# A change to a kernel

A Trainium2 kernel in Tile. Each change is traced through the code before it is run; then its result is given, and at the end why.

## The inputs

From the reference program:

~~~python
kernel_name = 'mk_adj_seq_d2_adj_512_4fa527'
~~~

The reference program's inputs, by name, type and shape:

~~~text
x: float32 [2708, 512]
adj: int32 [2708, 2708]
L0_gnn_Wq: float32 [512, 512]
L0_gnn_bq: float32 [512]
L0_gnn_Wk: float32 [512, 512]
L0_gnn_bk: float32 [512]
L0_gnn_Wv: float32 [512, 512]
L0_gnn_bv: float32 [512]
L0_gnn_Wo: float32 [512, 512]
L0_gnn_bo: float32 [512]
L0_gnn_W1: float32 [2048, 512]
L0_gnn_b1: float32 [2048]
L0_gnn_W2: float32 [512, 2048]
L0_gnn_b2: float32 [512]
L0_gnn_ln1_g: float32 [512]
L0_gnn_ln1_b: float32 [512]
L0_gnn_ln2_g: float32 [512]
L0_gnn_ln2_b: float32 [512]
L1_gnn_Wq: float32 [512, 512]
L1_gnn_bq: float32 [512]
L1_gnn_Wk: float32 [512, 512]
L1_gnn_bk: float32 [512]
L1_gnn_Wv: float32 [512, 512]
L1_gnn_bv: float32 [512]
L1_gnn_Wo: float32 [512, 512]
L1_gnn_bo: float32 [512]
L1_gnn_W1: float32 [2048, 512]
L1_gnn_b1: float32 [2048]
L1_gnn_W2: float32 [512, 2048]
L1_gnn_b2: float32 [512]
L1_gnn_ln1_g: float32 [512]
L1_gnn_ln1_b: float32 [512]
L1_gnn_ln2_g: float32 [512]
L1_gnn_ln2_b: float32 [512]
~~~

## The kernel

This version passes the check below. Parts that the changes do not touch are left out, as marked.

~~~python
from contextlib import ExitStack
import concourse.bass as bass
import concourse.tile as tile
from concourse import mybir
from concourse.masks import make_identity
from concourse._compat import with_exitstack
F32 = mybir.dt.float32
I32 = mybir.dt.int32
U16 = mybir.dt.uint16
BF16 = mybir.dt.bfloat16
AF = mybir.ActivationFunctionType
ALU = mybir.AluOpType
AX = mybir.AxisListType
PSUM = bass.MemoryType.PSUM
DRAM = bass.MemoryType.DRAM
P = 128
DM = 512
NH = 8
DK = DM // NH
FF = 2048
NC = DM // P
NP = NH // 2
NFC = FF // P
TB = 512
KB = 512
EPS = 1e-5
NEG = -1.0e9
LOWEST = -3.0e38
SAFE = 60.0
LIST = 24
SEG = 247
CAPS = (22, 14, 13, 12, 12, 11, 11, 10, 10, 9, 9, 9, 9, 8, 8, 8, 7, 7, 7, 6, 5, 3)
# ... lines 33 to 42 stand in the diff
    N = x.shape[0]
    NT = (N + P - 1) // P
    NKB = (N + KB - 1) // KB
    blocks = [(b, min(TB, N - b)) for b in range(0, N, TB)]
    const = ctx.enter_context(tc.tile_pool(name="const", bufs=1))
    big = ctx.enter_context(tc.tile_pool(name="big", bufs=1))
    dram = ctx.enter_context(tc.tile_pool(name="dram", bufs=1, space=DRAM))
    ident = const.tile([P, P], F32, name="ident")
    make_identity(nc, ident)
    mhalf = const.tile([P, 1], F32, name="mhalf")
    nc.gpsimd.memset(mhalf, -0.5)
    qT_d = dram.tile([DM, N], F32, name="qT_d")
    cT_d = dram.tile([DM, N], F32, name="cT_d")
    x1_d = dram.tile([N, DM], F32, name="x1_d")
    x1T_d = dram.tile([DM, N], F32, name="x1T_d")
    def chunked(ap):
        return ap.rearrange("(c p) n -> p c n", p=P)
    def spread(pool, vec, name):
        t = pool.tile([P, DM], F32, name=name)
        nc.sync.dma_start(out=t, in_=vec.to_broadcast([P, DM]))
        return t
    def project(w, srcT):
        kT = big.tile([P, NP, N], F32, tag="kT", name="kT")
        v = big.tile([P, NT, DM], F32, tag="v", name="v")
        with tc.tile_pool(name="pw", bufs=1) as pw, tc.tile_pool(
            name="px", bufs=3
        ) as px, tc.tile_pool(name="pp", bufs=4, space=PSUM) as pp:
            xs = {}
            def load(i):
                b, bw = blocks[i]
                xs[i] = px.tile([P, NC, TB], F32, tag="xg", name="xg")
                nc.sync.dma_start(out=xs[i][:, :, :bw], in_=chunked(srcT)[:, :, b : b + bw])
# ... lines 75 to 79 left out
            bk = pw.tile([P, NC], F32, name="bk")
            nc.sync.dma_start(out=bk, in_=w["bk"])
            bq = pw.tile([P, NC], F32, name="bq")
# ... lines 83 to 89 left out
                    ps = pp.tile([P, TB], F32, tag="ps", name="ps")
# ... lines 91 to 101 left out
                qs = px.tile([P, NC, TB], F32, tag="qs", name="qs", bufs=2)
                for m in range(NC):
                    ps = pp.tile([P, TB], F32, tag="ps", name="ps")
# ... lines 105 to 118 left out
                    ps = pp.tile([P, TB], F32, tag="ps", name="ps")
# ... lines 120 to 129 left out
    def attend(kT, v):
        with tc.tile_pool(name="aq", bufs=2) as aq, tc.tile_pool(
            name="am", bufs=2
        ) as am, tc.tile_pool(name="asc", bufs=4) as asc, tc.tile_pool(
            name="apt", bufs=6
        ) as apt, tc.tile_pool(name="asm", bufs=4) as asm, tc.tile_pool(
            name="ps_s", bufs=2, space=PSUM
        ) as ps_s, tc.tile_pool(name="ps_t", bufs=2, space=PSUM) as ps_t, tc.tile_pool(
# ... lines 138 to 144 left out
                aj = am.tile([P, N], I32, tag="aj", name="aj", bufs=1)
# ... lines 146 to 148 left out
                dg = asm.tile([P, P], F32, tag="dg", name="dg", bufs=1)
# ... lines 150 to 163 left out
                    ps = ps_s.tile([P, 2, KB], F32, tag="ps", name="ps")
# ... lines 165 to 252 left out
            def finish(t, j, s, rb, ct):
                weigh(t, j, s, rb, ct)
                if j == NP - 1:
                    q0, r = t * P, min(P, N - t * P)
                    nc.gpsimd.dma_start(out=chunked(cT_d)[:, :, q0 : q0 + r], in_=ct[:, :, :r])
# ... lines 258 to 269 left out
    def feed_forward(w, src, dst, dstT):
        w1 = big.tile([P, NC, FF], F32, tag="kT", name="w1")
        w2 = big.tile([P, NFC, DM], F32, tag="v", name="w2")
        with tc.tile_pool(name="fw", bufs=1) as fw, tc.tile_pool(
            name="fx", bufs=2
        ) as fx, tc.tile_pool(name="fh", bufs=NFC) as fh, tc.tile_pool(
            name="fs", bufs=4
        ) as fs, tc.tile_pool(name="ps_o", bufs=2, space=PSUM) as ps_o, tc.tile_pool(
            name="ps_t", bufs=2, space=PSUM
        ) as ps_t, tc.tile_pool(name="ps_f", bufs=3, space=PSUM) as ps_f:
# ... lines 280 to 287 left out
            def load(i):
                b, bw = blocks[i]
                cg = fx.tile([P, NC, TB], F32, tag="cg", name="cg")
                nc.sync.dma_start(out=cg[:, :, :bw], in_=chunked(cT_d)[:, :, b : b + bw])
                xs = []
                for t0 in range(0, bw, P):
                    r = min(P, bw - t0)
                    xt = fs.tile([P, DM], F32, tag="xt", name="xt", bufs=6)
                    nc.sync.dma_start(out=xt[:r], in_=src[b + t0 : b + t0 + r, :])
                    nc.gpsimd.tensor_tensor(xt[:r], xt[:r], bo[:r], ALU.add)
                    xs.append(xt)
                inputs[i] = (cg, xs)
# ... lines 300 to 397 left out
            hs = after_attention(0)
            hT = turn(0, hs)
            for i in range(len(blocks)):
# ... lines 401 to 405 left out
                if more:
                    hT = turn(i + 1, hs_next)
                finish(i, hs, fts)
                if more:
                    hs = hs_next
    for n, w in enumerate(layers):
        last = n == len(layers) - 1
        kT, v = project(w, xT if n == 0 else x1T_d)
        attend(kT, v)
        feed_forward(w, x if n == 0 else x1_d, out if last else x1_d, None if last else x1T_d)
@with_exitstack
def by_edges(ctx: ExitStack, tc: tile.TileContext, x, xT, adj, layers, out, good):
    nc = tc.nc
    N = x.shape[0]
    NT = (N + P - 1) // P
    LW = N - (NT - 1) * P
    NL = len(layers)
    assert len(CAPS) == NT and max(CAPS) < LIST
    by_hand = (mybir.EngineType.PE, mybir.EngineType.Activation, mybir.EngineType.SP)
    ctx.enter_context(tc.manual_schedule(engines=set(by_hand)))
    const = ctx.enter_context(tc.tile_pool(name="const", bufs=1))
    dram = ctx.enter_context(tc.tile_pool(name="dram", bufs=1, space=DRAM))
# ... lines 428 to 436 stand in the diff
    nc.gpsimd.memset(ones, 1.0)
    mhalf = const.tile([P, 1], F32, name="mhalf")
    nc.gpsimd.memset(mhalf, -0.5)
    idx = const.tile([P, NT, LIST], I32, name="idx")
    minus = const.tile([P, NT, LIST], F32, name="minus")
    ident_i = const.tile([P, NT], I32, name="ident_i")
    flags = const.tile([P, 4 + NL], F32, name="flags")
    nc.vector.memset(flags, 1.0)
    kv_d = [dram.tile([N, 2 * DM], F32, name=f"kv_d{n}") for n in range(NL)]
    q_d = [dram.tile([N, DM], F32, name=f"q_d{n}") for n in range(NL)]
    q_own = dram.tile([N, DM], F32, name="q_own")
    zT_d = [None] + [dram.tile([NT, P, NC, P], F32, name=f"zT_d{n}") for n in range(1, NL)]
    xb_d = [None] + [dram.tile([N, DM], F32, name=f"xb_d{n}") for n in range(1, NL)]
    rec_d = dram.tile([N, 32], F32, name="rec_d")
    def chunked(ap):
        return ap.rearrange("(c p) n -> p c n", p=P)
    def matrix(w, name, tag):
        src = chunked(w[name])
        t = wts.tile([P, src.shape[1], src.shape[2]], F32, tag=tag, name=tag)
        k = max(1, src.shape[1] // 4)
        for c in range(0, src.shape[1], k):
            nc.sync.dma_start(out=t[:, c : c + k, :], in_=src[:, c : c + k, :])
        return t
    def row(w, name, tag=None):
        t = rows.tile([P, DM], F32, tag=tag or name, name=name)
        nc.sync.dma_start(out=t, in_=w[name].to_broadcast([P, DM]))
        return t
    def given_column(w, name):
        t = small.tile([P, NC], F32, tag=name, name=name, bufs=1)
        nc.sync.dma_start(out=t, in_=w[name])
# ... lines 467 to 739 stand in the diff
        nc.sync.dma_start(out=q_own[g * P : g * P + r, :], in_=xr[:r])
    def checked():
        longer = small.tile([P, NT], F32, tag="longer", name="longer", bufs=1)
        for g in range(NT):
            nc.gpsimd.tensor_copy(longer[:, g : g + 1], minus[:, g, CAPS[g] : CAPS[g] + 1])
        most = small.tile([P, 1], F32, tag="most", name="most", bufs=1)
        nc.vector.tensor_reduce(most, longer, AX.X, ALU.max)
        nc.vector.tensor_scalar(flags[:, 1:2], most, 0.0, None, ALU.is_lt)
        least = small.tile([P, 2], F32, tag="least", name="least", bufs=1)
        nc.vector.memset(least, 0.0)
        nc.vector.tensor_reduce(least[:, 0:1], minus[:, : NT - 1, 0], AX.X, ALU.min)
        nc.vector.tensor_copy(least[:LW, 1:2], minus[:LW, NT - 1, 0:1])
        nc.vector.tensor_scalar(flags[:, 2:4], least, 0.0, None, ALU.is_equal)
    def fetch(n, to, table, g):
        r = size(g)
        if n == 0:
            gather(to[:r], table, ident_i[:r, g : g + 1])
        else:
            nc.sync.dma_start(out=to[:r], in_=table[g * P : g * P + r, :])
    def gather(to, table, s):
        nc.gpsimd.indirect_dma_start(
            out=to,
            out_offset=None,
            in_=table[:, :],
            in_offset=bass.IndirectOffsetOnAxis(ap=s, axis=0),
            bounds_check=N - 1,
            oob_is_err=False,
        )
    def asked(n, g):
        r = size(g)
        q = at.tile([P, DM], F32, tag="q", name="q", bufs=2)
        if n == 0 and g not in blocks[0] + blocks[1]:
            gather(q[:r], q_d[0], ident_i[:r, g : g + 1])
        else:
# ... lines 774 to 780 stand in the diff
        chunks = [(a, b - a) for a, b in zip(cuts, cuts[1:])]
        sc = at.tile([P, LIST, NH], F32, tag="sc", name="sc", bufs=2)
        p = at.tile([P, LIST, NH], F32, tag="p", name="p", bufs=2)
        acc = at.tile([P, SLOTS, DM], F32, tag="acc", name="acc", bufs=2)
        def load(s0, c):
            kv = at.tile([P, SLOTS, 2 * DM], F32, tag="kv", name="kv", bufs=KVB)
            for s in range(s0, s0 + c):
                gather(kv[:r, s - s0, :], kv_d[n], idx[:r, g, s : s + 1])
            return kv
        def weights(kv, s0, c):
            nc.vector.tensor_tensor(
                kv[:r, :c, :DM],
                kv[:r, :c, :DM],
                q[:r].unsqueeze(1).to_broadcast([r, c, DM]),
                ALU.mult,
            )
            nc.vector.tensor_reduce(
                sc[:r, s0 : s0 + c, :],
                kv[:r, :c, :DM].rearrange("p s (h d) -> p s h d", d=DK),
                AX.X,
                ALU.add,
            )
        def weigh(kv, s0, c):
# ... lines 804 to 808 left out
            for i in range(1, c):
                for h in range(NH):
                    hd = slice(h * DK, (h + 1) * DK)
                    nc.scalar.activation(
# ... lines 813 to 815 left out
                        scale=p[:r, s0 + i, h : h + 1],
# ... lines 817 to 828 left out
        before = None
# ... lines 830 to 859 left out
        got[g] = cx
# ... lines 861 to 885 left out
    class Layer:
        def __init__(self, n, w):
            self.n, self.w, self.w1, self.w2 = n, w, [], []
        def load_first(self):
            w = self.w
            self.wo = matrix(w, "Wo", "wo")
            self.bv = column(w, "bv")
            if self.n == 0:
                self.bo = row(w, "bo")
            self.g1 = row(w, "ln1_g")
            self.nb2 = column(w, "b2")
            nc.vector.tensor_scalar(self.nb2, self.nb2, -1.0, None, ALU.mult)
            self.b1 = small.tile([P, NFC], F32, tag="b1", name="b1", bufs=1)
            nc.sync.dma_start(out=self.b1, in_=w["b1"])
        def load_w1(self, j):
            t = wts.tile([P, NC, 2 * P], F32, tag=f"w1_{j}", name="w1")
            nc.sync.dma_start(
                out=t, in_=chunked(self.w["W1"])[:, :, 2 * P * j : 2 * P * (j + 1)]
            )
            self.w1.append(t)
        def load_w2(self, j):
            t = wts.tile([P, 2, DM], F32, tag=f"w2_{j}", name="w2")
            nc.sync.dma_start(out=t, in_=chunked(self.w["W2"])[:, 2 * j : 2 * j + 2, :])
            self.w2.append(t)
        def load_second(self, temp):
            w = self.w
            def sum_of(one, tag, other):
                t, u = row(w, one, tag), temp()
                nc.sync.dma_start(out=u, in_=other.to_broadcast([P, DM]))
                nc.vector.tensor_tensor(t, t, u, ALU.add)
                return t
            self.e1b2 = sum_of("ln1_b", "e1b2", w["b2"])
            self.g2 = row(w, "ln2_g")
            if self.n == NL - 1:
                self.e2 = row(w, "ln2_b", "e2")
            else:
                self.e2 = sum_of("ln2_b", "e2", layers[self.n + 1]["bo"])
# ... lines 923 to 929 left out
        def queries(self, block, pool=None):
            n = self.n
            if pool is not None:
                both = at.tile([P, SLOTS, 2 * DM], F32, tag="kv", name="zTs", bufs=KVB)
# ... lines 934 to 939 left out
                    zT = dn.tile([P, NC, P], F32, tag="zT", name="zT", bufs=1)
# ... lines 941 to 947 left out
        def query(self, g, zT):
            n, r = self.n, size(g)
            q = project(lambda c: zT[:, c, :r], r, self.wq, "q")
            qs = dn.tile([P, DM], F32, tag="row", name="qs", bufs=3)
            nc.vector.scalar_tensor_tensor(
                qs[:r], q[:r], DK**-0.5, self.bq[:r], ALU.mult, ALU.add
            )
            nc.sync.dma_start(out=q_d[n][g * P : g * P + r, :], in_=qs[:r])
        def attended(self, block, got):
            hs = []
            for g in block:
                r = size(g)
                cx = got.pop(g)
                xb = dn.tile([P, DM], F32, tag="row", name="xb", bufs=3)
                fetch(self.n, xb, x if self.n == 0 else xb_d[self.n], g)
                cT = dn.tile([P, NC, P], F32, tag="cT", name="cT", bufs=2)
                flip(cx, r, cT[:, :, :r], self.bv)
                o = project(lambda c: cT[:, c, :r], r, self.wo, "o")
                h = dn.tile([P, DM], F32, tag="h", name="h", bufs=4)
                nc.vector.tensor_tensor(h[:r], o[:r], xb[:r], ALU.add)
                if self.n == 0:
                    nc.vector.tensor_tensor(h[:r], h[:r], self.bo[:r], ALU.add)
                norm(h, r, self.g1, self.e1b2)
                hs.append(h)
            return hs
# ... lines 973 to 980 left out
        def feed_forward(self, block, hs, hT):
# ... lines 982 to 1015 left out
            for g, a, h in zip(block, accs, hs):
# ... lines 1017 to 1020 left out
                if self.n == NL - 1:
                    nc.gpsimd.indirect_dma_start(
                        out=out,
                        out_offset=bass.IndirectOffsetOnAxis(ap=ident_i[:r, g : g + 1], axis=0),
                        in_=z[:r],
                        in_offset=None,
                        bounds_check=N - 1,
                        oob_is_err=False,
# ... lines 1029 to 1031 left out
        def keys_values(self, block, zs):
            n = self.n + 1
            kvs = at.tile([P, SLOTS, 2 * DM], F32, tag="kv", name="kvs", bufs=KVB)
            for i, (g, z) in enumerate(zip(block, zs)):
                r = size(g)
                zT = dn.tile([P, NC, P], F32, tag="cT", name="zT", bufs=2)
                if r < P:
                    nc.gpsimd.memset(zT, 0.0)
                flip(z, r, zT[:, :, :r], self.nbo)
                kv = kvs[:, i, :]
                k = project(lambda c: zT[:, c, :r], r, self.kv[0], "k")
                nc.vector.tensor_tensor(kv[:r, :DM], k[:r], self.bk[:r], ALU.add)
                v = project(lambda c: zT[:, c, :r], r, self.kv[1], "v")
                nc.scalar.copy(kv[:r, DM:], v[:r])
                nc.gpsimd.indirect_dma_start(
                    out=kv_d[n][:, :],
                    out_offset=bass.IndirectOffsetOnAxis(ap=ident_i[:r, g : g + 1], axis=0),
                    in_=kv[:r],
                    in_offset=None,
                    bounds_check=N - 1,
                    oob_is_err=False,
# ... lines 1053 to 1098 stand in the diff
            more = k + 1 < NB
            asking = iter(())
# ... lines 1101 to 1107 stand in the diff
                if f in (0, 3, 6, 9):
                    next(asking, None)
# ... lines 1110 to 1117 stand in the diff
                    nxt.load_w1(f // 2)
                    if f > 2:
                        nxt.load_w2(f // 2 - 1)
                if f == 5 and behind:
                    now.keys_values(*behind)
# ... lines 1123 to 1154 stand in the diff
    nc.tensor.matmul(pr[:1, :1], ones[:, :1], held, start=True, stop=True)
    nc.vector.tensor_copy(good, pr[:1, :1])
def gnn_transformer(tc: tile.TileContext, x, xT, adj, layers, out):
    nc = tc.nc
    with tc.tile_pool(name="result", bufs=1) as result:
        good = result.tile([1, 1], F32, name="good")
        by_edges(tc, x, xT, adj, layers, out, good)
        redo = result.tile([1, 1], I32, name="redo")
        nc.vector.tensor_scalar(redo, good, P - 0.5, None, ALU.is_lt)
        again = nc.values_load(redo[0:1, 0:1], min_val=0, max_val=1)
        with tc.If(again > 0):
            by_rows(tc, x, xT, adj, layers, out)
_MATRICES = ("Wq", "Wk", "Wv", "Wo", "W1", "W2")
_COLUMNS = ("bq", "bk", "b1")
_ROWS = ("bv", "bo", "b2", "ln1_g", "ln1_b", "ln2_g", "ln2_b")
def kernel(**inputs):
# ... lines 1171 to 1173 left out
    from concourse import mybir as _mybir
    from concourse.bass_utils import run_bass_kernel_spmd as _run
# ... lines 1176 to 1180 left out
        return nc.dram_tensor(name, a.shape, _mybir.dt.from_np(a.dtype), kind="ExternalInput").ap()
    x = _np.asarray(inputs["x"])
    xa, xTa = given("in_x", x), given("in_xT", x.T)
    adj = given("in_adj", _np.asarray(inputs["adj"]))
# ... lines 1185 to 1199 left out
~~~

## The check

Each version is built for the chip and then run in the instruction-level simulator with its race detector on. The run must end, and the outputs must be finite and agree with the reference within bounds. A version can fail by a data race, a semaphore race, a deadlock, NaN or inf, wrong values, a read of memory that it has not written, or a refusal by the build. The simulator fills memory that was never written with NaN and refuses most reads of bytes that still belong to an earlier tile. Tile gives a tile its slot at its first write; tiles of one tag take their slots in the order in which the code first writes them, while other ready work may be reordered; a deadlock over slots is found when the kernel is built.

## Change 1, to the kernel above

~~~diff
--- before.py
+++ after.py
@@ -33,10 +33,12 @@
 SLOTS = 2
 KVB = 5
 CXB = 3
-AHEAD = 4
-LEAD = 1.5
-RANKED = 15
-OWN = 18
+AHEAD = 7
+XB, XBS = 256, 11
+LEAD = 1.3
+RANKED = 18
+QT = 6
+OWN = 6
 @with_exitstack
 def by_rows(ctx: ExitStack, tc: tile.TileContext, x, xT, adj, layers, out):
     nc = tc.nc
@@ -428,9 +430,11 @@
     wts = ctx.enter_context(tc.tile_pool(name="wts", bufs=1))
     rows = ctx.enter_context(tc.tile_pool(name="rows", bufs=1))
     small = ctx.enter_context(tc.tile_pool(name="small", bufs=4))
+    dn = ctx.enter_context(tc.tile_pool(name="dn", bufs=2))
     ps_a = ctx.enter_context(tc.tile_pool(name="ps_a", bufs=1, space=PSUM))
     ps_f = ctx.enter_context(tc.tile_pool(name="ps_f", bufs=2, space=PSUM))
     ps = ctx.enter_context(tc.tile_pool(name="ps", bufs=4, space=PSUM))
+    at = None
     ident = const.tile([P, P], F32, name="ident")
     make_identity(nc, ident)
     ones = const.tile([P, P], F32, name="ones")
@@ -467,273 +471,287 @@
         return t
     def turned_row(col, name, scale):
         t = rows.tile([P, DM], F32, tag=name, name=name)
+        dg = dn.tile([P, NC, P], F32, tag="row", name="dg", bufs=3)
+        for c in range(NC):
+            nc.vector.tensor_scalar(
+                dg[:, c, :], ident, col[:, c : c + 1], scale, ALU.mult, ALU.mult
+            )
+        yield t
         pr = ps.tile([P, DM], F32, tag="g", name="pr")
         for c in range(NC):
-            dg = small.tile([P, P], F32, tag="dg", name="dg", bufs=1)
-            nc.vector.tensor_scalar(dg, ident, col[:, c : c + 1], scale, ALU.mult, ALU.mult)
-            nc.tensor.matmul(pr[:, c * P : (c + 1) * P], ones, dg, start=True, stop=True)
+            nc.tensor.matmul(pr[:, c * P : (c + 1) * P], ones, dg[:, c, :], start=True, stop=True)
         nc.vector.tensor_copy(t, pr)
-        return t
     def project(xs, r, wm, name):
         o = ps.tile([P, DM], F32, tag="g", name=name)
         for c in range(NC):
             nc.tensor.matmul(o[:r], xs(c), wm[:, c, :], start=(c == 0), stop=(c == NC - 1))
         return o
+    def finish(steps):
+        for _ in steps:
+            pass
     def column(w, name):
         t = small.tile([P, NC], F32, tag=name, name=name, bufs=1)
         nc.sync.dma_start(out=t, in_=w[name].rearrange("o (c p) -> p (o c)", p=P))
         return t
     def size(g):
         return min(P, N - g * P)
-    def first(w, meanwhile):
-        with tc.tile_pool(name="pa", bufs=2) as pa:
-            codes = [pa.tile([P, N], F32, tag=f"code{i}", name="code", bufs=1) for i in range(2)]
-            def halves(code, kind, i):
-                return code.bitcast(kind).rearrange("p (n two) -> p n two", two=2)[:, :, i]
-            for code in codes:
-                nc.gpsimd.iota(
-                    halves(code, U16, 0),
-                    [[1, N]],
-                    base=1,
-                    channel_multiplier=0,
-                    allow_small_or_imprecise_dtypes=True,
-                )
-            diag = pa.tile([P, P], I32, tag="diag", name="diag", bufs=1)
-            nc.gpsimd.tensor_copy(diag, ident)
-            parts = [(m, min(SEG, N - m)) for m in range(0, N, SEG)]
-            eighth = pa.tile([P, NT, len(parts)], F32, tag="eighth", name="eighth", bufs=1)
-            nc.gpsimd.memset(eighth[:, NT - 1, :], 0.0)
-            top = pa.tile([P, NT, LIST], F32, tag="top", name="top", bufs=1)
-            nc.gpsimd.memset(top[:, NT - 1, :], 0.0)
-            rec = pa.tile([P, NT, 32], F32, tag="rec", name="rec", bufs=1)
-            nc.gpsimd.memset(rec, 0.0)
+    def lists_of(pa):
+        codes = [pa.tile([P, N], F32, tag=f"code{i}", name="code", bufs=1) for i in range(2)]
+        def halves(code, kind, i):
+            return code.bitcast(kind).rearrange("p (n two) -> p n two", two=2)[:, :, i]
+        for code in codes:
             nc.gpsimd.iota(
-                rec[:, :, LIST : LIST + 1],
-                [[P, NT], [1, 1]],
-                base=0,
-                channel_multiplier=1,
-                allow_small_or_imprecise_dtypes=True,
-            )
-            by = pa.tile([P, LIST], F32, tag="by", name="by", bufs=1)
-            nc.gpsimd.iota(
-                by,
-                [[-1, LIST]],
-                base=LIST,
+                halves(code, U16, 0),
+                [[1, N]],
+                base=1,
                 channel_multiplier=0,
                 allow_small_or_imprecise_dtypes=True,
             )
-            tri = pa.tile([P, P], F32, tag="tri", name="tri", bufs=1)
-            nc.gpsimd.affine_select(
-                tri,
-                ones,
-                [[1, P]],
-                ALU.is_gt,
-                0.0,
-                base=0,
-                channel_multiplier=-1,
-            )
-            new = pa.tile([P, NT, 32], F32, tag="new", name="new", bufs=1)
-            nc.gpsimd.memset(new, 0.0)
-            nc.gpsimd.dma_start(
-                out=rec_d[: (NT - 1) * P, :].rearrange("(g p) c -> p g c", p=P),
-                in_=new[:, : NT - 1, :],
-            )
-            nc.gpsimd.dma_start(out=rec_d[(NT - 1) * P :, :], in_=new[:LW, NT - 1, :])
-            def lists(t):
-                q0, r = t * P, size(t)
-                aj = pa.tile([P, N], I32, tag="aj", name="aj")
-                nc.sync.dma_start(out=aj[:r], in_=adj[q0 : q0 + r, :])
-                nc.gpsimd.tensor_tensor(
-                    aj[:r, q0 : q0 + r], aj[:r, q0 : q0 + r], diag[:r, :r], ALU.add
+        diag = pa.tile([P, P], I32, tag="diag", name="diag", bufs=1)
+        nc.gpsimd.tensor_copy(diag, ident)
+        parts = [(m, min(SEG, N - m)) for m in range(0, N, SEG)]
+        eighth = pa.tile([P, NT, len(parts)], F32, tag="eighth", name="eighth", bufs=1)
+        nc.gpsimd.memset(eighth[:, NT - 1, :], 0.0)
+        top = pa.tile([P, NT, LIST], F32, tag="top", name="top", bufs=1)
+        nc.gpsimd.memset(top[:, NT - 1, :], 0.0)
+        rec = pa.tile([P, NT, 32], F32, tag="rec", name="rec", bufs=1)
+        nc.gpsimd.memset(rec, 0.0)
+        nc.gpsimd.iota(
+            rec[:, :, LIST : LIST + 1],
+            [[P, NT], [1, 1]],
+            base=0,
+            channel_multiplier=1,
+            allow_small_or_imprecise_dtypes=True,
+        )
+        by = pa.tile([P, LIST], F32, tag="by", name="by", bufs=1)
+        nc.gpsimd.iota(
+            by,
+            [[-1, LIST]],
+            base=LIST,
+            channel_multiplier=0,
+            allow_small_or_imprecise_dtypes=True,
+        )
+        tri = pa.tile([P, P], F32, tag="tri", name="tri", bufs=1)
+        nc.gpsimd.affine_select(
+            tri,
+            ones,
+            [[1, P]],
+            ALU.is_gt,
+            0.0,
+            base=0,
+            channel_multiplier=-1,
+        )
+        new = pa.tile([P, NT, 32], F32, tag="new", name="new", bufs=1)
+        nc.gpsimd.memset(new, 0.0)
+        nc.gpsimd.dma_start(
+            out=rec_d[: (NT - 1) * P, :].rearrange("(g p) c -> p g c", p=P),
+            in_=new[:, : NT - 1, :],
+        )
+        nc.gpsimd.dma_start(out=rec_d[(NT - 1) * P :, :], in_=new[:LW, NT - 1, :])
+        def lists(t):
+            q0, r = t * P, size(t)
+            aj = pa.tile([P, N], I32, tag="aj", name="aj")
+            nc.sync.dma_start(out=aj[:r], in_=adj[q0 : q0 + r, :])
+            nc.gpsimd.tensor_tensor(
+                aj[:r, q0 : q0 + r], aj[:r, q0 : q0 + r], diag[:r, :r], ALU.add
+            )
+            code = codes[t % 2]
+            nc.scalar.activation(halves(code, BF16, 1)[:r], aj[:r], AF.Square)
+            tops = pa.tile([P, len(parts), 8], F32, tag="tops", name="tops")
+            for k, (m, mw) in enumerate(parts):
+                nc.vector.max(out=tops[:r, k, :], in_=code[:r, m : m + mw])
+            nc.gpsimd.tensor_copy(eighth[:r, t, :], tops[:r, :, 7])
+            left = tops.rearrange("p k e -> p (k e)")
+            for k in range(0, LIST, 8):
+                nc.vector.max(out=top[:r, t, k : k + 8], in_=left[:r])
+                if k + 8 < LIST:
+                    cb = pa.tile([P, len(parts) * 8], F32, tag="cb", name="cb")
+                    nc.vector.match_replace(
+                        out=cb[:r],
+                        in_to_replace=top[:r, t, k : k + 8],
+                        in_values=left[:r],
+                        imm_value=0.0,
+                    )
+                    left = cb
+        def ranked():
+            big = lambda name: pa.tile([P, NT, LIST], F32, tag=name, name=name, bufs=1)
+            has = big("has")
+            nc.vector.tensor_scalar(has, top, 0.5, None, ALU.is_gt)
+            low = top.bitcast(U16).rearrange("p t (e two) -> p t e two", two=2)[:, :, :, 0]
+            count = pa.tile([P, NT], F32, tag="count", name="count", bufs=1)
+            nc.vector.tensor_reduce(count, has, AX.X, ALU.add)
+            hot = big("hot")
+            nc.vector.tensor_tensor(
+                hot,
+                count.unsqueeze(2).to_broadcast([P, NT, LIST]),
+                by.unsqueeze(1).to_broadcast([P, NT, LIST]),
+                ALU.is_equal,
+            )
+            before = big("before")
+            half = NT // 2
+            halved = lambda big: big.rearrange("p (h t) e -> p h t e", h=2)
+            b2, h2 = halved(before), halved(hot)
+            nc.vector.memset(b2[:, :, 0, :], 0.0)
+            for t in range(1, half):
+                nc.vector.tensor_tensor(
+                    b2[:, :, t, :], b2[:, :, t - 1, :], h2[:, :, t - 1, :], ALU.add
                 )
-                code = codes[t % 2]
-                nc.scalar.activation(halves(code, BF16, 1)[:r], aj[:r], AF.Square)
-                tops = pa.tile([P, len(parts), 8], F32, tag="tops", name="tops")
-                for k, (m, mw) in enumerate(parts):
-                    nc.vector.max(out=tops[:r, k, :], in_=code[:r, m : m + mw])
-                nc.gpsimd.tensor_copy(eighth[:r, t, :], tops[:r, :, 7])
-                left = tops.rearrange("p k e -> p (k e)")
-                for k in range(0, LIST, 8):
-                    nc.vector.max(out=top[:r, t, k : k + 8], in_=left[:r])
-                    if k + 8 < LIST:
-                        cb = pa.tile([P, len(parts) * 8], F32, tag="cb", name="cb")
-                        nc.vector.match_replace(
-                            out=cb[:r],
-                            in_to_replace=top[:r, t, k : k + 8],
-                            in_values=left[:r],
-                            imm_value=0.0,
-                        )
-                        left = cb
-            def ranked():
-                big = lambda name: pa.tile([P, NT, LIST], F32, tag=name, name=name, bufs=1)
-                has = big("has")
-                nc.vector.tensor_scalar(has, top, 0.5, None, ALU.is_gt)
-                low = top.bitcast(U16).rearrange("p t (e two) -> p t e two", two=2)[:, :, :, 0]
-                count = pa.tile([P, NT], F32, tag="count", name="count", bufs=1)
-                nc.vector.tensor_reduce(count, has, AX.X, ALU.add)
-                hot = big("hot")
+            a2 = pa.tile([P, 2, LIST], F32, tag="sum0", name="sum0", bufs=1)
+            nc.vector.tensor_tensor(a2, b2[:, :, half - 1, :], h2[:, :, half - 1, :], ALU.add)
+            nc.vector.tensor_tensor(
+                b2[:, 1, :, :],
+                b2[:, 1, :, :],
+                a2[:, 0, :].unsqueeze(1).to_broadcast([P, half, LIST]),
+                ALU.add,
+            )
+            a = pa.tile([P, LIST], F32, tag="sum1", name="sum1", bufs=1)
+            nc.vector.tensor_tensor(a, a2[:, 0, :], a2[:, 1, :], ALU.add)
+            run = pa.tile([P, LIST], F32, tag="run0", name="run0", bufs=1)
+            nc.vector.memset(run[:, 0:1], 0.0)
+            nc.vector.tensor_copy(run[:, 1:], a[:, : LIST - 1])
+            step, k = 1, 1
+            while step < LIST:
+                nxt = pa.tile([P, LIST], F32, tag=f"run{k}", name=f"run{k}", bufs=1)
+                nc.vector.tensor_copy(nxt[:, :step], run[:, :step])
                 nc.vector.tensor_tensor(
-                    hot,
-                    count.unsqueeze(2).to_broadcast([P, NT, LIST]),
-                    by.unsqueeze(1).to_broadcast([P, NT, LIST]),
-                    ALU.is_equal,
+                    nxt[:, step:], run[:, step:], run[:, : LIST - step], ALU.add
                 )
-                before = big("before")
-                half = NT // 2
-                halved = lambda big: big.rearrange("p (h t) e -> p h t e", h=2)
-                b2, h2 = halved(before), halved(hot)
-                nc.vector.memset(b2[:, :, 0, :], 0.0)
-                for t in range(1, half):
-                    nc.vector.tensor_tensor(
-                        b2[:, :, t, :], b2[:, :, t - 1, :], h2[:, :, t - 1, :], ALU.add
+                run, step, k = nxt, 2 * step, k + 1
+            nc.vector.tensor_tensor(
+                before, before, run.unsqueeze(1).to_broadcast([P, NT, LIST]), ALU.add
+            )
+            at = pa.tile([P, NT], F32, tag="at", name="at", bufs=1)
+            for h in range(2):
+                ts = slice(h * half, (h + 1) * half)
+                pr = ps.tile([P, DM], F32, tag="g", name="pr")
+                w = half * LIST
+                nc.tensor.matmul(
+                    pr[:, :w],
+                    tri,
+                    hot[:, ts, :].rearrange("p t e -> p (t e)"),
+                    start=True,
+                    stop=False,
+                )
+                nc.tensor.matmul(
+                    pr[:, :w],
+                    ones,
+                    before[:, ts, :].rearrange("p t e -> p (t e)"),
+                    start=False,
+                    stop=True,
+                )
+                nc.vector.tensor_tensor(
+                    hot[:, ts, :].rearrange("p t e -> p (t e)"),
+                    hot[:, ts, :].rearrange("p t e -> p (t e)"),
+                    pr[:, :w],
+                    ALU.mult,
+                )
+                nc.vector.tensor_reduce(at[:, ts], hot[:, ts, :], AX.X, ALU.add)
+            ranks = pa.tile([P, NT], I32, tag="ranks", name="ranks", bufs=1)
+            nc.vector.tensor_copy(ranks, at)
+            nc.vector.tensor_tensor(rec[:, :, :LIST], has, low, ALU.mult)
+            moved = []
+            for t in range(NT):
+                r = size(t)
+                move = nc.gpsimd.indirect_dma_start(
+                    out=rec_d[:, :],
+                    out_offset=bass.IndirectOffsetOnAxis(ap=ranks[:r, t : t + 1], axis=0),
+                    in_=rec[:r, t, :],
+                    in_offset=None,
+                    bounds_check=N - 1,
+                    oob_is_err=False,
+                )
+                tc.declare_no_dep(move.ins, group="moved", reason="no two tokens have one rank")
+                tc.add_to_no_dep_group("moved", move.ins)
+                moved.append(move)
+            back = nc.sync.dma_start(
+                out=new[:, : NT - 1, :],
+                in_=rec_d[: (NT - 1) * P, :].rearrange("(g p) c -> p g c", p=P),
+            )
+            rest = nc.sync.dma_start(out=new[:LW, NT - 1, :], in_=rec_d[(NT - 1) * P :, :])
+            for load in (back, rest):
+                for move in moved:
+                    tc.add_manual_dep(
+                        load.ins,
+                        move.ins.name,
+                        mybir.DependencyInfo(
+                            mybir.DependencyClass.Sync, mybir.DependencyReason.DATA
+                        ),
+                        reason="every list is in its place",
                     )
-                a2 = pa.tile([P, 2, LIST], F32, tag="sum0", name="sum0", bufs=1)
-                nc.vector.tensor_tensor(a2, b2[:, :, half - 1, :], h2[:, :, half - 1, :], ALU.add)
-                nc.vector.tensor_tensor(
-                    b2[:, 1, :, :],
-                    b2[:, 1, :, :],
-                    a2[:, 0, :].unsqueeze(1).to_broadcast([P, half, LIST]),
-                    ALU.add,
-                )
-                a = pa.tile([P, LIST], F32, tag="sum1", name="sum1", bufs=1)
-                nc.vector.tensor_tensor(a, a2[:, 0, :], a2[:, 1, :], ALU.add)
-                run = pa.tile([P, LIST], F32, tag="run0", name="run0", bufs=1)
-                nc.vector.memset(run[:, 0:1], 0.0)
-                nc.vector.tensor_copy(run[:, 1:], a[:, : LIST - 1])
-                step, k = 1, 1
-                while step < LIST:
-                    nxt = pa.tile([P, LIST], F32, tag=f"run{k}", name=f"run{k}", bufs=1)
-                    nc.vector.tensor_copy(nxt[:, :step], run[:, :step])
-                    nc.vector.tensor_tensor(
-                        nxt[:, step:], run[:, step:], run[:, : LIST - step], ALU.add
-                    )
-                    run, step, k = nxt, 2 * step, k + 1
-                nc.vector.tensor_tensor(
-                    before, before, run.unsqueeze(1).to_broadcast([P, NT, LIST]), ALU.add
-                )
-                at = pa.tile([P, NT], F32, tag="at", name="at", bufs=1)
-                for h in range(2):
-                    ts = slice(h * half, (h + 1) * half)
-                    pr = ps.tile([P, DM], F32, tag="g", name="pr")
-                    w = half * LIST
-                    nc.tensor.matmul(
-                        pr[:, :w],
-                        tri,
-                        hot[:, ts, :].rearrange("p t e -> p (t e)"),
-                        start=True,
-                        stop=False,
-                    )
-                    nc.tensor.matmul(
-                        pr[:, :w],
-                        ones,
-                        before[:, ts, :].rearrange("p t e -> p (t e)"),
-                        start=False,
-                        stop=True,
-                    )
-                    nc.vector.tensor_tensor(
-                        hot[:, ts, :].rearrange("p t e -> p (t e)"),
-                        hot[:, ts, :].rearrange("p t e -> p (t e)"),
-                        pr[:, :w],
-                        ALU.mult,
-                    )
-                    nc.vector.tensor_reduce(at[:, ts], hot[:, ts, :], AX.X, ALU.add)
-                ranks = pa.tile([P, NT], I32, tag="ranks", name="ranks", bufs=1)
-                nc.vector.tensor_copy(ranks, at)
-                nc.vector.tensor_tensor(rec[:, :, :LIST], has, low, ALU.mult)
-                moved = []
-                for t in range(NT):
-                    r = size(t)
-                    move = nc.gpsimd.indirect_dma_start(
-                        out=rec_d[:, :],
-                        out_offset=bass.IndirectOffsetOnAxis(ap=ranks[:r, t : t + 1], axis=0),
-                        in_=rec[:r, t, :],
-                        in_offset=None,
-                        bounds_check=N - 1,
-                        oob_is_err=False,
-                    )
-                    tc.declare_no_dep(move.ins, group="moved", reason="no two tokens have one rank")
-                    tc.add_to_no_dep_group("moved", move.ins)
-                    moved.append(move)
-                back = nc.sync.dma_start(
-                    out=new[:, : NT - 1, :],
-                    in_=rec_d[: (NT - 1) * P, :].rearrange("(g p) c -> p g c", p=P),
-                )
-                rest = nc.sync.dma_start(out=new[:LW, NT - 1, :], in_=rec_d[(NT - 1) * P :, :])
-                for load in (back, rest):
-                    for move in moved:
-                        tc.add_manual_dep(
-                            load.ins,
-                            move.ins.name,
-                            mybir.DependencyInfo(
-                                mybir.DependencyClass.Sync, mybir.DependencyReason.DATA
-                            ),
-                            reason="every list is in its place",
-                        )
-                nc.vector.tensor_copy(ident_i, new[:, :, LIST])
-                nc.vector.tensor_scalar(
-                    idx, new[:, :, :LIST], 1.0, 1.0, ALU.max, ALU.subtract
-                )
-                nc.vector.tensor_scalar(
-                    minus, new[:, :, :LIST], 0.0, NEG, ALU.is_equal, ALU.mult
-                )
-                most = pa.tile([P, 1], F32, tag="most", name="most", bufs=1)
-                nc.vector.tensor_reduce(most, eighth, AX.XY, ALU.max)
-                nc.vector.tensor_scalar(flags[:, 0:1], most, 0.5, None, ALU.is_le)
-            xg = {}
-            def load(i):
-                b, bw = i * TB, min(TB, N - i * TB)
-                xg[i] = pa.tile([P, NC, TB], F32, tag="xg", name="xg")
-                nc.sync.dma_start(out=xg[i][:, :, :bw], in_=chunked(xT)[:, :, b : b + bw])
-            def tokens(t):
-                i, c0 = t * P // TB, t * P % TB
-                return lambda c: xg[i][:, c, c0 : c0 + size(t)]
-            cols = given_column(w, "bq"), given_column(w, "bk")
-            load(0)
-            wk = matrix(w, "Wk", "wk")
-            bq = turned_row(cols[0], "bq", DK**-0.5)
-            bk = turned_row(cols[1], "bk", 1.0)
-            wv = matrix(w, "Wv", "wv")
-            lists(0)
-            wq = matrix(w, "Wq", "wq")
-            done, made = 1, []
-            def written():
-                t, kv, qs = made.pop(0)
-                r = size(t)
-                nc.scalar.dma_start(out=kv_d[0][t * P : t * P + r, :], in_=kv[:r])
-                nc.scalar.dma_start(out=q_d[0][t * P : t * P + r, :], in_=qs[:r])
+            nc.gpsimd.tensor_copy(ident_i, new[:, :, LIST])
+            nc.gpsimd.tensor_scalar(idx, new[:, :, :LIST], 1.0, 1.0, ALU.max, ALU.subtract)
+            nc.gpsimd.tensor_scalar(
+                minus, new[:, :, :LIST], 0.0, NEG, ALU.is_equal, ALU.mult
+            )
+            most = pa.tile([P, 1], F32, tag="most", name="most", bufs=1)
+            nc.vector.tensor_reduce(most, eighth, AX.XY, ALU.max)
+            nc.vector.tensor_scalar(flags[:, 0:1], most, 0.5, None, ALU.is_le)
+        return lists, ranked
+    def first(w, meanwhile):
+        nonlocal at
+        xg = []
+        def load():
+            i = len(xg)
+            b = i % XBS * XB
+            bw = min(XB, N - b)
+            t = wts.tile([P, NC, XB], F32, tag=f"w1_{5 + i % 3}", name="xg")
+            nc.sync.dma_start(out=t[:, :, :bw], in_=chunked(xT)[:, :, b : b + bw])
+            xg.append(t)
+        def tokens(t, again):
+            i, c0 = t * P // XB, t * P % XB
+            if c0 == 0 and len(xg) < 2 * XBS:
+                load()
+            xs = xg[i + again * XBS]
+            return lambda c: xs[:, c, c0 : c0 + size(t)]
+        cols = given_column(w, "bq"), given_column(w, "bk")
+        load()
+        wk = matrix(w, "Wk", "wk")
+        turning = turned_row(cols[1], "bk", 1.0)
+        bk = next(turning)
+        finish(turning)
+        wv = matrix(w, "Wv", "wv")
+        with tc.tile_pool(name="pa", bufs=2) as pa:
+            lists, ranked = lists_of(pa)
+            done, before = 0, None
             for t in range(NT):
-                if t % (TB // P) == 1 and (t + 3) * P < N:
-                    load(t * P // TB + 1)
-                while done < min(NT, 1 + LEAD * (t + 1)):
-                    lists(done)
-                    done += 1
                 if t == RANKED:
                     ranked()
                 r = size(t)
-                xs = tokens(t)
-                kv = pa.tile([P, 2 * DM], F32, tag="kvs", name="kvs")
+                xs = tokens(t, 0)
+                kv = wts.tile([P, 2 * DM], F32, tag=f"w2_{5 + t % 3}", name="kvs")
                 k = project(xs, r, wk, "k")
                 nc.vector.tensor_tensor(kv[:r, :DM], k[:r], bk[:r], ALU.add)
                 v = project(xs, r, wv, "v")
                 nc.scalar.copy(kv[:r, DM:], v[:r])
-                q = project(xs, r, wq, "q")
-                qs = pa.tile([P, DM], F32, tag="qs", name="qs")
-                nc.vector.scalar_tensor_tensor(
-                    qs[:r], q[:r], DK**-0.5, bq[:r], ALU.mult, ALU.add
-                )
-                made.append((t, kv, qs))
-                own = OWN <= t < OWN + 2
-                while len(made) > (0 if own or t in (RANKED, NT - 1) else 1):
-                    written()
-                meanwhile(t, lambda: pa.tile([P, DM], F32, tag="qs", name="temp"))
-                for g in blocks[t - OWN] if own else ():
-                    own_queries(pa, g, bq, wq)
-    def own_queries(pool, g, bq, wq):
+                if before:
+                    nc.scalar.dma_start(**before)
+                before = dict(out=kv_d[0][t * P : t * P + r, :], in_=kv[:r])
+                if t == 0:
+                    load()
+                while done < min(NT, 1 + LEAD * t):
+                    lists(done)
+                    done += 1
+                if t == QT:
+                    wq = matrix(w, "Wq", "wq")
+                    turning = turned_row(cols[0], "bq", DK**-0.5)
+                    bq = next(turning)
+                    finish(turning)
+            nc.scalar.dma_start(**before)
+        at = ctx.enter_context(tc.tile_pool(name="at", bufs=2))
+        for t in range(NT):
+            r = size(t)
+            q = project(tokens(t, 1), r, wq, "q")
+            qs = dn.tile([P, DM], F32, tag="row", name="qs", bufs=3)
+            nc.vector.scalar_tensor_tensor(qs[:r], q[:r], DK**-0.5, bq[:r], ALU.mult, ALU.add)
+            nc.sync.dma_start(out=q_d[0][t * P : t * P + r, :], in_=qs[:r])
+            for g in blocks[t - OWN] if OWN <= t < OWN + 2 else ():
+                own_queries(g, bq, wq)
+            meanwhile(t)
+    def own_queries(g, bq, wq):
         r = size(g)
-        xr = pool.tile([P, DM], F32, tag="qs", name="xr")
+        xr = dn.tile([P, DM], F32, tag="row", name="xr", bufs=3)
         gather(xr[:r], x, ident_i[:r, g : g + 1])
-        zT = pool.tile([P, 2 * DM], F32, tag="kvs", name="xrT")[:, :DM]
-        zT = zT.rearrange("p (c t) -> p c t", t=P)
+        zT = dn.tile([P, NC, P], F32, tag="cT", name="zT", bufs=2)
         flip(xr, r, zT[:, :, :r])
         q = project(lambda c: zT[:, c, :r], r, wq, "q")
         nc.vector.scalar_tensor_tensor(xr[:r], q[:r], DK**-0.5, bq[:r], ALU.mult, ALU.add)
@@ -774,7 +792,7 @@
             table = q_own if n == 0 else q_d[n]
             nc.sync.dma_start(out=q[:r], in_=table[g * P : g * P + r, :])
         return q
-    def attention(n, at, peak, g, q, got):
+    def attention(n, peak, g, q, got):
         r, S = size(g), CAPS[g]
         k = (S + SLOTS - 1) // SLOTS
         cuts = [-(-S * i // k) for i in range(k + 1)]
@@ -1053,46 +1071,63 @@
                 )
                 nc.sync.dma_start(out=zT_d[n][g], in_=zT)
                 nc.sync.dma_start(out=xb_d[n][g * P : g * P + r, :], in_=z[:r])
-    stack = ctx.enter_context(ExitStack())
     now = Layer(0, layers[0])
-    def meanwhile(t, temp):
-        if t == RANKED:
-            now.load_first()
-            now.load_second(temp)
-        if t > RANKED + 1 and len(now.w1) < NFC // 2:
-            for _ in range(3):
-                if len(now.w1) < NFC // 2:
-                    now.load_w1(len(now.w1))
-                    now.load_w2(len(now.w2))
     blocks = [(NT - 1, NT - 2)] + [
         (i, NT - 3 - i) for i in (*range(5, 8), *range(5), *range(8, NT // 2 - 1))
     ]
     NB = len(blocks)
     order = [g for block in blocks for g in block]
+    def attend(n, got):
+        peak = small.tile([P, NT], F32, tag="peak", name="peak", bufs=1)
+        nc.vector.memset(peak, 0.0)
+        q = asked(n, order[0])
+        for i, g in enumerate(order):
+            after = asked(n, order[i + 1]) if i + 1 < NT else None
+            yield from attention(n, peak, g, q, got)
+            q = after
+        nc.vector.tensor_reduce(flags[:, 4 + n : 5 + n], peak, AX.X, ALU.max)
+        nc.vector.tensor_scalar(
+            flags[:, 4 + n : 5 + n], flags[:, 4 + n : 5 + n], SAFE, None, ALU.is_le
+        )
+    def through(k):
+        while blocks[k][-1] not in got:
+            next(ahead)
+    got = {}
+    ahead = attend(0, got)
+    early = {}
+    def meanwhile(t):
+        if t == 1:
+            now.load_first()
+        if t == 3:
+            now.load_second(temp)
+        if t > 3 and len(now.w2) < 5:
+            (now.load_w2 if len(now.w2) < len(now.w1) else now.load_w1)(len(now.w2))
+        if t > OWN + 1 and len(got) < CXB:
+            next(ahead)
+        if t == NT - 2:
+            through(0)
+            early[0] = now.attended(blocks[0], got)
+    def temp():
+        return dn.tile([P, DM], F32, tag="row", name="temp", bufs=3)
     first(layers[0], meanwhile)
-    dn = stack.enter_context(tc.tile_pool(name="dn", bufs=2))
-    at = stack.enter_context(tc.tile_pool(name="at", bufs=2))
+    for j in range(len(now.w1), NFC // 2):
+        now.load_w1(j)
+        now.load_w2(j)
     behind, pool = None, []
     for n in range(NL):
         last = n == NL - 1
         nxt = None if last else Layer(n + 1, layers[n + 1])
-        peak = small.tile([P, NT], F32, tag="peak", name="peak", bufs=1)
-        nc.vector.memset(peak, 0.0)
-        got = {}
-        def attend():
-            q = asked(n, order[0])
-            for i, g in enumerate(order):
-                after = asked(n, order[i + 1]) if i + 1 < NT else None
-                yield from attention(n, at, peak, g, q, got)
-                q = after
-        ahead = attend()
-        def through(k):
-            while blocks[k][-1] not in got:
-                next(ahead)
-        through(0)
-        while pool:
-            now.query(*pool.pop(0))
-        hs = now.attended(blocks[0], got)
+        if n > 0:
+            got = {}
+            ahead = attend(n, got)
+            while pool:
+                now.query(*pool.pop(0))
+            through(0)
+            for k in range(4, AHEAD):
+                finish(now.queries(blocks[k]))
+            hs = now.attended(blocks[0], got)
+        else:
+            hs = early[0]
         hT = now.turned(blocks[0], hs)
         behind = None
         for k, block in enumerate(blocks):
@@ -1101,7 +1136,7 @@
             if n > 0 and k + AHEAD < NB:
                 asking = now.queries(blocks[k + AHEAD])
             for f, zs in enumerate(now.feed_forward(block, hs, hT)):
-                steps = 1 + (n > 0 and f % 2)
+                steps = 1 + (f % (4 if n == 0 else 2) == 1)
                 while f < NFC and len(got) < CXB - 1 and steps:
                     next(ahead, None)
                     steps -= 1
@@ -1110,8 +1145,14 @@
                 if not last and k == 0 and f == 1:
                     now.load_next()
                 if not last and k == 0 and f == 8:
-                    now.bk = turned_row(now.cols[1], "bk", 1.0)
-                    nxt.bq = turned_row(now.cols[0], "bq", DK**-0.5)
+                    turning = [
+                        turned_row(now.cols[1], "bk", 1.0),
+                        turned_row(now.cols[0], "bq", DK**-0.5),
+                    ]
+                    now.bk, nxt.bq = [next(turn) for turn in turning]
+                if not last and k == 0 and f == 10:
+                    for turn in turning:
+                        finish(turn)
                 if k == 1 and n == 0 and f == 8:
                     checked()
                 if not last and not more and f % 2 and f < NFC:
@@ -1123,32 +1164,27 @@
                     behind = None
                 if not last and not more and f in (7, 9):
                     i = f - 7
-                    for _ in nxt.queries(blocks[i] + blocks[i + 1], pool):
-                        pass
+                    finish(nxt.queries(blocks[i] + blocks[i + 1], pool))
                 if more and f == 11:
                     through(k + 1)
                     hs_next = now.attended(blocks[k + 1], got)
                 if not last and not more and f == 6:
                     nxt.load_first()
-            for _ in asking:
-                pass
+            finish(asking)
             if not last:
                 behind = (block, zs)
             if more:
                 hs = hs_next
                 hT = now.turned(blocks[k + 1], hs)
+        finish(ahead)
         if not last:
             nxt.wq = now.wq
-            for _ in range(4):
+            for _ in range(2):
                 nxt.query(*pool.pop(0))
             now.keys_values(*behind)
             nxt.load_w2(NFC // 2 - 1)
-            nxt.load_second(lambda: dn.tile([P, DM], F32, tag="row", name="temp", bufs=3))
+            nxt.load_second(temp)
             now = nxt
-        nc.vector.tensor_reduce(flags[:, 4 + n : 5 + n], peak, AX.X, ALU.max)
-        nc.vector.tensor_scalar(
-            flags[:, 4 + n : 5 + n], flags[:, 4 + n : 5 + n], SAFE, None, ALU.is_le
-        )
     held = small.tile([P, 1], F32, tag="held", name="held", bufs=1)
     nc.vector.tensor_reduce(held, flags, AX.X, ALU.min)
     pr = ps.tile([P, DM], F32, tag="g", name="pr")
~~~

### Trace

1. Hunks in order.
   - Constants: `AHEAD` 4 to 7, `XB, XBS = 256, 11`, `LEAD` 1.3, `RANKED` 18, `QT` 6, `OWN` 6.
   - `dn` opens at the top; `at = None` is bound later inside `first`.
   - `turned_row` becomes a generator, with `dg` in dn tag "row" (3 slots); `finish` drains generators.
   - `lists_of` holds the list code; three ops in `ranked` move from Vector to GpSimd.
   - `first`: x chunks use tags w1_5..w1_7, kvs use w2_5..w2_7, and queries form a second loop after `pa` closes.
   - `own_queries` uses dn tags "row" and "cT"; `attention` loses its `at` parameter.
   - The main part makes `attend` a top-level generator, starts attention inside `first`, keeps `early[0]`, changes the pool pops from 4 to 2, and adds `finish(ahead)`.

2. Sizes. CAPS has 22 entries, so NT = 22 and N lies in 2689..2816; XBS*XB = 2816 covers it. A w1 tile and an xg tile are both [P,4,256] F32, 4096 bytes. A w2 tile and a kvs tile are both 1024 floats.

3. Does an x chunk overwrite one still to be read? First loop: one load up front; at t=0 `tokens` loads xg[1] and `if t == 0: load()` loads xg[2]. At t=2 xg[3] takes xg[0]'s slot, whose readers t=0 and 1 are already in PE order. At t=2m xg[m+2] replaces xg[m-1]. At t=20 xg[12] is loaded, length 13. Second loop: t=0 reads xg[11] and loads xg[13] over xg[10], read last at t=20 and 21. The last load is xg[21] at t=16, then `len(xg) < 2 * XBS` stops it. Indices hold throughout.

4. kvs: tile t takes the slot of t-3. Its store is issued in iteration t-2 by `nc.scalar.dma_start(**before)`, so it precedes the reuse, and the final store follows the loop. All of `kv_d[0]` is therefore written before any gather.

5. Weights against these tags: from t=4 to t=13 `meanwhile` alternates `load_w1(0)`, `load_w2(0)` up to index 4. Tags 5 to 7 are loaded only after `first` returns, by `range(len(now.w1), NFC // 2)`. The scratch tags do not meet live weights.

6. Are all lists made before `ranked()` at t=18? At the end of t=16 the bound is min(22, 21.8), so `done` reaches 22. The rank matmuls and the reload come after. `ident_i`, `idx` and `minus` are whole writes on GpSimd between SBUF tiles, which GpSimd can reach; no PSUM operand appears.

7. Space: `dn` now coexists with `pa`. At N=2708, padded to 32 bytes: codes 21696, aj 21696, diag 512, eighth 992, top 2112, rec 2816, by 96, tri 512, new 2816, tops 704, cb 704, has/hot/before 6336, and the small ones about 1184; total near 62176. `at` has kv 40960, acc 8192, q 4096, sc 1536, p 1536, or 56320, plus hidden tags; three context tiles of 2048, if they live there, give 62464. `dn` plus `at` already coexisted in the passing code, so the peak appears not to grow, though the hidden tags keep the total from being formed.

8. Name `at`: `nonlocal at` rebinds the variable that `asked`, `attention`, `queries` and `keys_values` read. `ranked` has its own local `at`, which does not leak. The first use of the pool is `asked` at t=8, after the binding.

9. Row slots. In `turned_row` the four dg writes precede the yield and the matmuls release dg. At f=8 two dg tiles hold two of three "row" slots until f=10. For n=0 the visible users between are none (`attended` comes at f=11). For a middle layer, one qs at f=9 has the third slot and its store releases it. At t=3 `temp` waits on qs slots whose stores were issued earlier on SP. No cycle in the printed lines.

10. Early attention: does a gather from `q_d[0]` come before the rows are written? `asked` uses `q_own` for groups of blocks 0 and 1, here 21, 20, 5, 14, written at t=6 and 7. `next(ahead)` begins at t=8. The fifth group, 6, is asked only when the fourth attention starts, that is, after the third completes. Before t=21 there are 13 plain steps, t=8 to 20. Chunks of the first three: caps 3, 5, 11 give 2+3+6 = 11.

11. With one yield per chunk the twelfth step, at t=19, would gather `q_d[0]` with rows 2560 and up unwritten. The yields stand in left-out lines. The step counts give a hint: 16 steps plus extra per block, with caps of about 19 per pair, suggest roughly two yields per chunk. Then the 22 yields outlast the 13 steps. `through(0)` at t=20 suggests the same, since it would have nothing to do otherwise. This stays open rather than proved.

12. `early[0]` at t=20: wo, bv, bo, g1 came at t=1, e1b2 at t=3; cx of groups 21 and 20 exist after `through(0)`; h has 4 slots and 2 are held. `hs = early[0]` reads those same tiles, and w1, w2 are not needed before the main loop.

13. Later layers: `got` and `ahead` are rebound in the scope that `through` reads. Eight pooled queries sit in two kv tiles; two are done before `keys_values`, which takes a third of five slots; six follow in `while pool`. Queries for blocks 4 to 6 come before the loop, and blocks 7 to 10 at k=0 to 3, earlier than attention asks for them. `finish(ahead)` makes sure that the flag reduction has run before the next peak memset, and all flags precede `held`.

14. SP order: loads into tags 5 to 7 wait on PE t=20 and 21, whose inputs come from SP DMAs already issued. The reload of `new` waits on Pool moves that depend on earlier work only.

15. Forecast: a pass is expected. The riskiest new access is the `q_d[0]` gather begun inside the query loop; the `q_own` branch of `asked` covers the first four groups, and only a short yield count would break it, as a read of unwritten rows.

Verdict before the run: it passes the check (chance of passing: 69 in 100).

### Result

The version passed the check.

## Why change 1 passed

A near version produced NaN or inf:

~~~text
NonfiniteError: kv_d0_101 has 4096 nan elements, 20% of the runs that the gather moves
~~~

From that version to this one (the hunks that bear on the fault; one other is left out):

~~~diff
--- before.py
+++ after.py
@@ -35,8 +35,9 @@
 CXB = 3
 AHEAD = 7
-XB = 256
-LEAD = 2
-RANKED = 13
-OWN = 17
+XB, XBS = 256, 11
+LEAD = 1.3
+RANKED = 18
+QT = 6
+OWN = 6
 @with_exitstack
 def by_rows(ctx: ExitStack, tc: tile.TileContext, x, xT, adj, layers, out):
@@ -689,64 +690,59 @@
     def first(w, meanwhile):
         nonlocal at
-        made, xg = [], {}
-        def load(i):
-            b, bw = i * XB, min(XB, N - i * XB)
-            if bw > 0:
-                xg[i] = wts.tile([P, NC, XB], F32, tag=f"w1_{5 + i % 3}", name="xg")
-                nc.sync.dma_start(out=xg[i][:, :, :bw], in_=chunked(xT)[:, :, b : b + bw])
-        def written():
-            t, kv, qs = made.pop(0)
-            r = size(t)
-            nc.scalar.dma_start(out=kv_d[0][t * P : t * P + r, :], in_=kv[:r])
-            nc.scalar.dma_start(out=q_d[0][t * P : t * P + r, :], in_=qs[:r])
+        xg = []
+        def load():
+            i = len(xg)
+            b = i % XBS * XB
+            bw = min(XB, N - b)
+            t = wts.tile([P, NC, XB], F32, tag=f"w1_{5 + i % 3}", name="xg")
+            nc.sync.dma_start(out=t[:, :, :bw], in_=chunked(xT)[:, :, b : b + bw])
+            xg.append(t)
+        def tokens(t, again):
+            i, c0 = t * P // XB, t * P % XB
+            if c0 == 0 and len(xg) < 2 * XBS:
+                load()
+            xs = xg[i + again * XBS]
+            return lambda c: xs[:, c, c0 : c0 + size(t)]
         cols = given_column(w, "bq"), given_column(w, "bk")
-        load(0)
+        load()
         wk = matrix(w, "Wk", "wk")
         turning = turned_row(cols[1], "bk", 1.0)
         bk = next(turning)
         finish(turning)
-        turning = turned_row(cols[0], "bq", DK**-0.5)
-        bq = next(turning)
         wv = matrix(w, "Wv", "wv")
-        wq = None
-        def tokens(t, beside):
-            i, c0 = t * P // XB, t * P % XB
-            if c0 == 0 and t > 0:
-                load(i + 1)
-            r = size(t)
-            xs = lambda c: xg[i][:, c, c0 : c0 + r]
-            kv = wts.tile([P, 2 * DM], F32, tag=f"w2_{5 + t % 3}", name="kvs")
-            k = project(xs, r, wk, "k")
-            nc.vector.tensor_tensor(kv[:r, :DM], k[:r], bk[:r], ALU.add)
-            v = project(xs, r, wv, "v")
-            nc.scalar.copy(kv[:r, DM:], v[:r])
-            beside()
-            q = project(xs, r, wq, "q")
-            qs = dn.tile([P, DM], F32, tag="row", name="qs", bufs=3)
-            nc.vector.scalar_tensor_tensor(qs[:r], q[:r], DK**-0.5, bq[:r], ALU.mult, ALU.add)
-            made.append((t, kv, qs))
         with tc.tile_pool(name="pa", bufs=2) as pa:
             lists, ranked = lists_of(pa)
-            done = 0
-            def beside():
-                nonlocal done, wq
+            done, before = 0, None
+            for t in range(NT):
+                if t == RANKED:
+                    ranked()
+                r = size(t)
+                xs = tokens(t, 0)
+                kv = wts.tile([P, 2 * DM], F32, tag=f"w2_{5 + t % 3}", name="kvs")
+                k = project(xs, r, wk, "k")
+                nc.vector.tensor_tensor(kv[:r, :DM], k[:r], bk[:r], ALU.add)
+                v = project(xs, r, wv, "v")
+                nc.scalar.copy(kv[:r, DM:], v[:r])
+                if before:
+                    nc.scalar.dma_start(**before)
+                before = dict(out=kv_d[0][t * P : t * P + r, :], in_=kv[:r])
                 if t == 0:
-                    wq = matrix(w, "Wq", "wq")
+                    load()
                 while done < min(NT, 1 + LEAD * t):
                     lists(done)
                     done += 1
-                if t == 0:
-                    load(1)
+                if t == QT:
+                    wq = matrix(w, "Wq", "wq")
+                    turning = turned_row(cols[0], "bq", DK**-0.5)
+                    bq = next(turning)
                     finish(turning)
-            for t in range(RANKED):
-                tokens(t, beside)
-                if t > 0:
-                    written()
-            written()
-            ranked()
+            nc.scalar.dma_start(**before)
         at = ctx.enter_context(tc.tile_pool(name="at", bufs=2))
-        for t in range(RANKED, NT):
-            tokens(t, lambda: None)
-            written()
+        for t in range(NT):
+            r = size(t)
+            q = project(tokens(t, 1), r, wq, "q")
+            qs = dn.tile([P, DM], F32, tag="row", name="qs", bufs=3)
+            nc.vector.scalar_tensor_tensor(qs[:r], q[:r], DK**-0.5, bq[:r], ALU.mult, ALU.add)
+            nc.sync.dma_start(out=q_d[0][t * P : t * P + r, :], in_=qs[:r])
             for g in blocks[t - OWN] if OWN <= t < OWN + 2 else ():
                 own_queries(g, bq, wq)
@@ -1101,16 +1097,12 @@
     early = {}
     def meanwhile(t):
-        if t == RANKED:
+        if t == 1:
             now.load_first()
-        if t == RANKED + 1:
+        if t == 3:
             now.load_second(temp)
-        if t > RANKED + 1:
-            for _ in range(2):
-                if len(now.w2) < 5:
-                    (now.load_w2 if len(now.w2) < len(now.w1) else now.load_w1)(len(now.w2))
-        if t > OWN:
-            for _ in range(3):
-                if len(got) < CXB:
-                    next(ahead)
+        if t > 3 and len(now.w2) < 5:
+            (now.load_w2 if len(now.w2) < len(now.w1) else now.load_w1)(len(now.w2))
+        if t > OWN + 1 and len(got) < CXB:
+            next(ahead)
         if t == NT - 2:
             through(0)
~~~

The change starts layer 0's attention inside `first`, and each attention chunk gathers rows of `kv_d[0]` picked by `idx`, which can be any token. A gather issued before a row's store has no store to depend on.

The near version did that. Its second loop, `for t in range(RANKED, NT)`, still projected keys and values and stored them through `written()`. Its `meanwhile` called `next(ahead)` once `t > OWN`, so from t=18 with `OWN = 17`. At t=18 the stores of token tiles 19 to 21 had not been issued. The message fits: a row of `kv_d[0]` has 1024 floats, so 4096 NaN elements are 4 rows, and 20% makes 20 rows gathered. That is likely the short last group, which `order` puts first; the message names no group.

Now the loop that fills `kv_d[0]` runs over all NT token tiles and is followed by `nc.scalar.dma_start(**before)`. Only then does `at` open and the query loop run, which alone calls `meanwhile`. The second loop leaves only query rows unwritten, and `asked` reads `q_own` for the groups of blocks 0 and 1. The rule, that a row's store must be issued before its gather, comes from the code and the message.

On a chip. No chip run of this version is shown, and a pass in the simulator leaves that open.

The trace in hindsight. Step 4 decided it: "All of `kv_d[0]` is therefore written before any gather", the property the near version lacked. One inference in step 11 is false: it reads `through(0)` at t=20 as a sign of two yields per chunk because it "would have nothing to do otherwise". Groups 21 and 20 have 2+3 = 5 chunks, so at two yields each the 13 plain steps finish both groups before that call too, and the call says nothing for that count. The recount holds: 2+3+6 = 11 chunks, 13 plain steps from t=8 to 20, `xg[21]` loaded at t=16, 22 lists done by t=16.

Steps 10 and 11 omit the guard `len(got) < CXB`, which stops plain stepping after three finished groups; whether it blocks the twelfth step depends on where the left-out lines yield. Two yields per chunk was a guess; the pass settles that no unwritten query row was read, not the count. Step 7 rested on hidden tags, step 9 on left-out users of "row"; the pass closes both for the build and simulator.

To carry over. When a consumer that gathers arbitrary rows of a DRAM table is moved earlier, check that every row's store is issued before the first gather, table by table, not only the rows of the current group.
